# A change to a kernel

A Trainium2 kernel in Tile for eight cores. Each change is traced through the code before it is run; then its result is given, and at the end why.

## The inputs

From the reference program:

~~~python
kernel_name = 'mk_prb_d1_jaxref_r8_a4a056'
~~~

The reference program's inputs, by name, type and shape, before any split over the cores:

~~~text
L0_attn_residual: bfloat16 [32, 256, 128]
L0_attn_W_Q: bfloat16 [16, 128, 64]
L0_attn_W_K: bfloat16 [16, 128, 64]
L0_attn_W_V: bfloat16 [16, 128, 64]
L0_attn_W_O: bfloat16 [1024, 128]
L0_attn_b_Q: bfloat16 [16, 64]
L0_attn_b_K: bfloat16 [16, 64]
L0_attn_b_V: bfloat16 [16, 64]
L0_attn_b_O: bfloat16 [128]
L0_ffn_Wq: bfloat16 [128, 128]
L0_ffn_routers: bfloat16 [255, 128]
L0_ffn_leaf_keys: bfloat16 [256, 128]
L0_ffn_leaf_values: bfloat16 [256, 128]
L0_ffn_Wout_w: bfloat16 [128, 128]
L0_ffn_Wout_b: bfloat16 [128]
~~~

## The kernel

This version passes the check below.

~~~python
import numpy as np
import concourse.tile as tile
from concourse import bass, mybir
from concourse.libnrt import get_dma_mask_from_physical, logical_to_physical_core_id
F32 = mybir.dt.float32
BF = mybir.dt.bfloat16
ALU = mybir.AluOpType
ACTF = mybir.ActivationFunctionType
ET = mybir.EngineType
NB = 4
NT = 8
NG = 8
def input_shard_spec():
    return {"L0_attn_residual": (("core_a", "core_b", "hbm"), None, None)}
def kernel(tc, ins, outs):
    nc = tc.nc
    out = outs[0]
    x_d = ins["L0_attn_residual"]
    from contextlib import ExitStack
    st = ExitStack()
    with st:
        const = st.enter_context(tc.tile_pool(name="const", bufs=1))
        work = st.enter_context(tc.tile_pool(name="work", bufs=2))
        ps_s = st.enter_context(tc.tile_pool(name="ps_s", bufs=2, space=bass.MemoryType.PSUM))
        ps_m = st.enter_context(tc.tile_pool(name="ps_m", bufs=4, space=bass.MemoryType.PSUM))
        def misc(dt=F32):
            return ps_m.tile([128, 512 if dt == F32 else 1024], dt, name="m", tag="m")
        x_sb = const.tile([128, NT, 128], BF, name="x_sb")
        xv = x_d.rearrange("b (s p) m -> p (b s) m", p=128)
        wq = const.tile([128, 16, 64], BF, name="wq")
        wk = const.tile([128, 16, 64], BF, name="wk")
        wv = const.tile([128, 16, 64], BF, name="wv")
        wo = const.tile([128, NG, 128], BF, name="wo")
        bias_in = const.tile([24, 128], BF, name="bias_in")
        rout = const.tile([128, 2, 128], BF, name="rout")
        fwq = const.tile([128, 128], BF, name="fwq")
        lv_in = const.tile([128, 2, 128], BF, name="lv_in")
        wout_in = const.tile([128, 128], BF, name="wout_in")
        brow = const.tile([1, 2, 128], BF, name="brow")
        wqd = ins["L0_attn_W_Q"].rearrange("h m d -> m h d")
        wkd = ins["L0_attn_W_K"].rearrange("h m d -> m h d")
        wvd = ins["L0_attn_W_V"].rearrange("h m d -> m h d")
        r_d = ins["L0_ffn_routers"]
        def bload(eng, i, n):
            eng.dma_start(out=bias_in[8 * i:8 * i + 8, :], in_=ins[n].rearrange("(g t) d -> g (t d)", t=2))
        nc.vector.memset(rout[:, 1, :], 0.0)
        nc.sync.dma_start(out=x_sb[:, 0:2, :], in_=xv[:, 0:2, :])
        bload(nc.scalar, 0, "L0_attn_b_Q")
        bload(nc.scalar, 1, "L0_attn_b_K")
        bload(nc.scalar, 2, "L0_attn_b_V")
        nc.sync.dma_start(out=wq[:, 0:8, :], in_=wqd[:, 0:8, :])
        nc.scalar.dma_start(out=wk[:, 0:8, :], in_=wkd[:, 0:8, :])
        nc.sync.dma_start(out=wv[:, 0:8, :], in_=wvd[:, 0:8, :])
        nc.sync.dma_start(out=wv[:, 8:16, :], in_=wvd[:, 8:16, :])
        nc.sync.dma_start(out=x_sb[:, 2:4, :], in_=xv[:, 2:4, :])
        nc.sync.dma_start(out=wq[:, 8:16, :], in_=wqd[:, 8:16, :])
        nc.sync.dma_start(out=wk[:, 8:16, :], in_=wkd[:, 8:16, :])
        nc.sync.dma_start(out=rout[:, 0, :], in_=r_d[0:128, :])
        nc.sync.dma_start(out=rout[0:127, 1, :], in_=r_d[128:255, :])
        nc.sync.dma_start(out=fwq[:], in_=ins["L0_ffn_Wq"][:, :])
        nc.sync.dma_start(out=lv_in[:], in_=ins["L0_ffn_leaf_values"].rearrange("(i two) d -> i two d", two=2))
        nc.sync.dma_start(out=wout_in[:], in_=ins["L0_ffn_Wout_w"][:, :])
        nc.sync.dma_start(out=wo[:], in_=ins["L0_attn_W_O"].rearrange("(g p) m -> p g m", p=128))
        nc.sync.dma_start(out=brow[:, 0, :], in_=ins["L0_attn_b_O"][:].unsqueeze(0))
        nc.sync.dma_start(out=brow[:, 1, :], in_=ins["L0_ffn_Wout_b"][:].unsqueeze(0))
        nc.sync.dma_start(out=x_sb[:, 4:8, :], in_=xv[:, 4:8, :])
        ident = const.tile([128, 128], BF, name="ident")
        nc.gpsimd.memset(ident[:], 0.0)
        nc.gpsimd.affine_select(out=ident[:], in_=ident[:], pattern=[[-1, 128]],
                                compare_op=ALU.not_equal, fill=1.0, base=0, channel_multiplier=1)
        ones = const.tile([128, 512], BF, name="ones")
        nc.vector.memset(ones[:], 1.0)
        v_sb = const.tile([128, NT, 16, 65], BF, name="v_sb")
        nc.vector.memset(v_sb[:, :, :, 64:65], 1.0)
        mhalf = const.tile([128, 2], F32, name="mhalf")
        nc.vector.memset(mhalf[:], -0.5)
        def warm(n):
            for _ in range(n):
                pm = misc()
                nc.tensor.matmul(pm[:], ones[:, 0:128], ones[:], start=True, stop=True)
        xn = const.tile([128, NT, 128], BF, name="xn")
        xnT = const.tile([128, NT, 128], BF, name="xnT")
        stats = const.tile([128, NT, 6], F32, name="stats")
        mv = const.tile([128, NT, 2], F32, name="mv")
        rstd = const.tile([128, NT], F32, name="rstd")
        def ln_stats(b):
            sl = slice(2 * b, 2 * b + 2)
            for t in range(2 * b, 2 * b + 2):
                nc.vector.bn_stats(out=stats[:, t, :], in_=x_sb[:, t, :])
            for t in range(2 * b, 2 * b + 2):
                nc.vector.bn_aggr(out=mv[:, t, :], in_=stats[:, t, :])
            nc.vector.tensor_scalar(out=rstd[:, sl], in0=mv[:, sl, 1], scalar1=1e-5, scalar2=None, op0=ALU.add)
            nc.gpsimd.tensor_tensor(out=rstd[:, sl], in0=rstd[:, sl], in1=mhalf[:], op=ALU.pow)
        def ln_norm(b):
            for t in range(2 * b, 2 * b + 2):
                nc.vector.tensor_scalar(out=xn[:, t, :], in0=x_sb[:, t, :], scalar1=mv[:, t, 0:1],
                                        scalar2=rstd[:, t:t + 1], op0=ALU.subtract, op1=ALU.mult)
        def ln_T(b):
            sl = slice(2 * b, 2 * b + 2)
            pt = misc(BF)
            for i, t in enumerate(range(2 * b, 2 * b + 2)):
                nc.tensor.transpose(pt[:, i * 128:(i + 1) * 128], xn[:, t, :], ident[:])
            nc.vector.tensor_copy(out=xnT[:, sl, :], in_=pt[:, 0:256].rearrange("p (t m) -> p t m", t=2))
        biasT = const.tile([128, 24], F32, name="biasT")
        bvT = const.tile([128, NG], BF, name="bvT")
        def prep_bias():
            pt = misc(BF)
            nc.tensor.transpose(pt[:, 0:24], bias_in[:], ident[0:24, 0:24])
            nc.vector.tensor_copy(out=biasT[:], in_=pt[:, 0:24])
            nc.vector.tensor_copy(out=bvT[:], in_=pt[:, 16:24])
        rT = const.tile([128, 256], BF, name="rT")
        RT = const.tile([128, 256], BF, name="RT")
        lwT = const.tile([128, 3, 128], BF, name="lwT")
        LV = const.tile([128, 2, 128], BF, name="LV")
        xc = const.tile([128, NT, 128], F32, name="xc")
        bsum = const.tile([128, 128], F32, name="bsum")
        def prep_r1():
            pt = misc(BF)
            for i in range(2):
                nc.tensor.transpose(pt[:, i * 128:(i + 1) * 128], rout[:, i, :], ident[:])
            nc.vector.tensor_copy(out=rT[:], in_=pt[:, 0:256])
        def prep_r2():
            pm = misc()
            nc.tensor.matmul(pm[:, 0:256], fwq[:], rT[:], start=True, stop=True)
            nc.scalar.copy(out=RT[:], in_=pm[:, 0:256])
        def prep_l1():
            pt = misc(BF)
            for i in range(2):
                nc.tensor.transpose(pt[:, i * 128:i * 128 + 128], lv_in[:, i, :], ident[:])
            nc.tensor.transpose(pt[:, 256:384], wout_in[:], ident[:])
            nc.vector.tensor_copy(out=lwT[:], in_=pt[:, 0:384].rearrange("p (t m) -> p t m", t=3))
        def prep_l2():
            nc.gpsimd.tensor_tensor(out=lwT[:, 1, :], in0=lwT[:, 1, :], in1=lwT[:, 0, :], op=ALU.subtract)
            pm = misc()
            for i in range(2):
                nc.tensor.matmul(pm[:, i * 128:i * 128 + 128], lwT[:, i, :], lwT[:, 2, :], start=True, stop=True)
            nc.scalar.copy(out=LV[:], in_=pm[:, 0:256].rearrange("p (t m) -> p t m", t=2))
        def prep_const():
            pm = misc()
            for g in range(NG):
                nc.tensor.matmul(pm[:, 0:128], bvT[:, g:g + 1].broadcast_to([128, 128]), wo[:, g, :],
                                 start=(g == 0), stop=False)
            nc.tensor.matmul(pm[:, 0:128], ones[0:1, 0:128], brow[:, 0, :], start=False, stop=False)
            nc.tensor.matmul(pm[:, 0:128], ones[0:1, 0:128], brow[:, 1, :], start=False, stop=True)
            nc.vector.tensor_copy(out=bsum[:], in_=pm[:, 0:128])
        def prep_xc(b):
            sl = slice(2 * b, 2 * b + 2)
            nc.gpsimd.tensor_tensor(out=xc[:, sl, :], in0=bsum[:].unsqueeze(1).broadcast_to([128, 2, 128]),
                                    in1=x_sb[:, sl, :], op=ALU.add)
        qkT = {}
        qkP = {}
        vP = {}
        sP = {}
        tP = {}
        def stage_qk(b, g):
            pm = misc()
            rhs = xnT[:, 2 * b:2 * b + 2, :]
            nc.tensor.matmul(pm[:, 0:256], wq[:, 2 * g:2 * g + 2, :], rhs, start=True, stop=True)
            nc.tensor.matmul(pm[:, 256:512], wk[:, 2 * g:2 * g + 2, :], rhs, start=True, stop=True)
            qkP[b, g] = pm
        def evac_qk(b, g):
            pm = qkP.pop((b, g))
            t = work.tile([128, 2, 256], BF, name="qkT", tag="qkT", bufs=6)
            bias = biasT[:, 0:16].rearrange("p (w g) -> p w g", w=2)[:, :, g:g + 1].broadcast_to([128, 2, 256])
            nc.vector.tensor_tensor(out=t[:], in0=pm[:].rearrange("p (w n) -> p w n", w=2), in1=bias, op=ALU.add)
            qkT[b, g] = t
        def stage_v(b, c):
            hf, t = c // 2, 2 * b + c % 2
            pm = misc()
            nc.tensor.matmul(pm[:], xnT[:, t, :], wv[:, 8 * hf:8 * hf + 8, :], start=True, stop=True)
            vP[b, c] = pm
        def evac_v(b, c):
            hf, t = c // 2, 2 * b + c % 2
            pm = vP.pop((b, c))
            nc.scalar.copy(out=v_sb[:, t, 8 * hf:8 * hf + 8, 0:64], in_=pm[:].rearrange("p (h d) -> p h d", h=8))
        pP = {}
        def stage_s(b, g):
            t = qkT.pop((b, g))
            s = ps_s.tile([128, 2, 512], F32, name="s", tag="s")
            for kt in range(2):
                for hd in range(2):
                    r = slice(64 * hd, 64 * hd + 64)
                    o = s[:, hd, 0:256] if kt == 0 else s[:, hd, 256:384]
                    nc.tensor.matmul(o, t[r, 1, kt * 128:kt * 128 + 128], t[r, 0, kt * 128:256], start=True, stop=True)
            sP[b, g] = s
        def stage_p(b, g):
            s = sP.pop((b, g))
            p = work.tile([128, 2, 3, 128], BF, name="p", tag="p", bufs=6)
            nc.scalar.activation(out=p[:].rearrange("p h c q -> p h (c q)"), in_=s[:, :, 0:384], func=ACTF.Exp, scale=0.125)
            nc.gpsimd.affine_select(out=p[:, :, 0:3:2, :], in_=p[:, :, 0:3:2, :], pattern=[[0, 2], [0, 2], [1, 128]],
                                    compare_op=ALU.is_ge, fill=0.0, base=0, channel_multiplier=-1)
            pP[b, g] = p
        oN = {}
        oP = {}
        def stage_o(b, g):
            o = misc()
            ov = o[:, 0:260].rearrange("p (t h c) -> p t h c", t=2, c=65)
            p = pP.pop((b, g))
            for hd in range(2):
                h = 2 * g + hd
                nc.tensor.matmul(ov[:, 0, hd, :], p[:, hd, 0, :], v_sb[:, 2 * b, h, :], start=True, stop=True)
                nc.tensor.matmul(ov[:, 1, hd, :], p[:, hd, 1, :], v_sb[:, 2 * b, h, :], start=True, stop=False)
                nc.tensor.matmul(ov[:, 1, hd, :], p[:, hd, 2, :], v_sb[:, 2 * b + 1, h, :], start=False, stop=True)
            oP[b, g] = ov
        def stage_n(b, gs):
            rs = {}
            for g in gs:
                rs[g] = work.tile([128, 2, 2], F32, name="r", tag="r", bufs=4)
                nc.vector.reciprocal(out=rs[g][:], in_=oP[b, g][:, :, :, 64])
            for g in gs:
                on = work.tile([128, 2, 2, 64], BF, name="on", tag="on", bufs=6)
                nc.vector.tensor_tensor(out=on[:], in0=oP.pop((b, g))[:, :, :, 0:64],
                                        in1=rs[g][:].unsqueeze(3).broadcast_to([128, 2, 2, 64]), op=ALU.mult)
                oN[b, g] = on
        oT = {}
        def stage_t(b, g4):
            if b not in oT:
                oT[b] = work.tile([128, NG, 2, 128], BF, name="oT", tag="oT", bufs=3)
            pt = misc(BF)
            for pr in range(2):
                on = oN.pop((b, 2 * g4 + pr))
                for t in range(2):
                    c = (2 * pr + t) * 128
                    nc.tensor.transpose(pt[:, c:c + 128], on[:, t, :, :], ident[:])
            tP[b, g4] = pt
        def evac_t(b, g4, eng):
            pt = tP.pop((b, g4))
            dst = oT[b][:, 2 * g4:2 * g4 + 2, :, :]
            src = pt[:, 0:512].rearrange("p (g t q) -> p g t q", g=2, t=2)
            if eng is nc.scalar:
                nc.scalar.copy(out=dst, in_=src)
            else:
                nc.vector.tensor_copy(out=dst, in_=src)
        gates = {}
        feat = {}
        def ffn_gate(hf, i):
            if hf not in gates:
                gates[hf] = work.tile([128, 4, 256], F32, name="gate", tag="gate", bufs=2)
            g = gates[hf]
            pm = misc()
            for j in range(2):
                nc.tensor.matmul(pm[:, j * 256:j * 256 + 256], xnT[:, 4 * hf + 2 * i + j, :], RT[:], start=True, stop=True)
            nc.scalar.activation(out=g[:, 2 * i:2 * i + 2, :], in_=pm[:].rearrange("p (t n) -> p t n", t=2),
                                 func=ACTF.Tanh, scale=0.5)
        def ffn_tree(hf):
            g = gates[hf]
            steps = []
            steps.append(lambda: nc.vector.tensor_scalar(out=g[:], in0=g[:], scalar1=0.5, scalar2=0.5, op0=ALU.mult, op1=ALU.add))
            lps = [work.tile([128, 4, 1 << l, 2], F32, name=f"lp{l}", tag=f"lp{l}", bufs=1) for l in range(6)]
            f = work.tile([128, 4, 2, 128], BF, name="feat", tag="feat", bufs=2)
            feat[hf] = f
            l0 = lps[0]
            steps.append(lambda: nc.gpsimd.tensor_copy(out=l0[:, :, :, 1], in_=g[:, :, 0:1]))
            steps.append(lambda: nc.gpsimd.tensor_scalar(out=l0[:, :, :, 0], in0=g[:, :, 0:1], scalar1=-1.0, scalar2=1.0,
                                                         op0=ALU.mult, op1=ALU.add))
            for l in range(1, 7):
                n = 1 << l
                cur = lps[l - 1][:].rearrange("p t n w -> p t (n w)")
                gl = g[:, :, n - 1:2 * n - 1]
                nx = lps[l][:] if l < 6 else f[:, :, 0, :].rearrange("p t (n w) -> p t n w", w=2)
                def mk(cur=cur, gl=gl, nx=nx):
                    nc.gpsimd.tensor_tensor(out=nx[:, :, :, 1], in0=cur, in1=gl, op=ALU.mult)
                def mk2(cur=cur, nx=nx):
                    nc.gpsimd.tensor_tensor(out=nx[:, :, :, 0], in0=cur, in1=nx[:, :, :, 1], op=ALU.subtract)
                steps += [mk, mk2]
            steps.append(lambda: nc.gpsimd.tensor_tensor(out=f[:, :, 1, :], in0=f[:, :, 0, :], in1=g[:, :, 127:255], op=ALU.mult))
            return steps
        fT = {}
        fP = {}
        def ffn_t(b):
            f = feat[b // 2]
            pt = misc(BF)
            for t in range(2):
                for w in range(2):
                    c = (2 * t + w) * 128
                    nc.tensor.transpose(pt[:, c:c + 128], f[:, 2 * (b % 2) + t, w, :], ident[:])
            fP[b] = pt
        def evac_f(b):
            pt = fP.pop(b)
            ft = work.tile([128, 2, 2, 128], BF, name="fT", tag="fT", bufs=2)
            nc.vector.tensor_copy(out=ft[:], in_=pt[:, 0:512].rearrange("p (t w q) -> p t w q", t=2, w=2))
            fT[b] = ft
        out_sb = const.tile([128, NT, 128], BF, name="out_sb")
        acc = {}
        def e_start(b, ng):
            acc[b] = [misc(), misc()] if b == NB - 1 else [misc()] * 2
            for t in range(2):
                o = acc[b][t][:, t * 128:t * 128 + 128]
                nc.tensor.matmul(o, fT[b][:, t, 0, :], LV[:, 0, :], start=True, stop=False)
                nc.tensor.matmul(o, fT[b][:, t, 1, :], LV[:, 1, :], start=False, stop=False)
                for g in range(ng):
                    nc.tensor.matmul(o, oT[b][:, g, t, :], wo[:, g, :], start=False, stop=(g == NG - 1))
        def e_finish(b, ng):
            for t in range(2):
                o = acc[b][t][:, t * 128:t * 128 + 128]
                for g in range(ng, NG):
                    nc.tensor.matmul(o, oT[b][:, g, t, :], wo[:, g, :], start=False, stop=(g == NG - 1))
            if b == NB - 1:
                for t in range(2):
                    nc.vector.tensor_tensor(out=out_sb[:, 2 * b + t, :], in0=acc[b][t][:, t * 128:t * 128 + 128],
                                            in1=xc[:, 2 * b + t, :], op=ALU.add)
            else:
                sl = slice(2 * b, 2 * b + 2)
                nc.vector.tensor_tensor(out=out_sb[:, sl, :], in0=acc[b][0][:, 0:256].rearrange("p (t m) -> p t m", t=2),
                                        in1=xc[:, sl, :], op=ALU.add)
        recv = const.tile([128, 7, NT, 128], BF, name="recv")
        cc = st.enter_context(tc.collective(replica_groups=[list(range(8))], shared_outs=[recv[:]], sems=4))
        ov = out.rearrange("(r b) (s p) m -> r b p s m", r=8, p=128)
        def nmask(src_l, dst_l):
            return bin(get_dma_mask_from_physical(logical_to_physical_core_id(src_l), logical_to_physical_core_id(dst_l))).count("1")
        def send(b):
            sl = slice(2 * b, 2 * b + 2)
            nc.sync.dma_start(out=ov[0, b], in_=out_sb[:, sl, :])
            for arm in tc.SwitchCoreId([ET.Pool, ET.SP], n=128):
                rank = arm.logical % 8
                root = logical_to_physical_core_id(arm.logical - rank)
                if rank == 0:
                    if b == 0:
                        cc.wait_entry_barrier(synchronizes=[recv[:]])
                    cc.wait_inc(cc.sems[b], sum(nmask(arm.logical + r, arm.logical) for r in range(1, 8)),
                                acquire=[recv[:, :, sl, :]])
                    for r in range(1, 8):
                        nc.sync.dma_start(out=ov[r, b], in_=recv[:, r - 1, sl, :])
                else:
                    mask = get_dma_mask_from_physical(logical_to_physical_core_id(arm.logical), root)
                    cc.remote_dma(recv[:, rank - 1, sl, :], out_sb[:, sl, :], remote_sem=cc.sems[b],
                                  pid=root % 8, routing_id=arm.pa.rid, dma_engine_mask=mask)
        NU = 4 * NB
        extra = {}
        def at(i, *fs):
            extra.setdefault(i, []).extend(fs)
        trees = {}
        def tree(hf, lo, hi):
            if hf not in trees:
                trees[hf] = ffn_tree(hf)
            for f in trees[hf][lo:hi]:
                f()
        def ft(b):
            ffn_t(b)
            evac_f(b)
        def e_all(b):
            e_start(b, NG)
            e_finish(b, NG)
        at(-1, lambda: ln_stats(1))
        at(0, lambda: ln_norm(1), lambda: ln_T(1))
        at(1, prep_r1, prep_l1)
        at(2, prep_r2, prep_l2, lambda: ln_stats(2))
        at(3, lambda: ln_norm(2), lambda: ffn_gate(0, 0), lambda: ln_T(2), prep_const)
        at(4, lambda: ffn_gate(0, 1), lambda: tree(0, 0, 3), lambda: ln_stats(3))
        at(5, lambda: tree(0, 3, 9), lambda: ln_norm(3), lambda: ln_T(3))
        at(6, lambda: tree(0, 9, 11), lambda: ffn_gate(1, 0))
        at(7, lambda: tree(0, 11, 13), lambda: ffn_gate(1, 1), lambda: prep_xc(0))
        at(8, lambda: tree(0, 13, 16), lambda: tree(1, 0, 3))
        at(9, lambda: tree(1, 3, 7), lambda: ft(0))
        at(10, lambda: tree(1, 7, 10), lambda: e_all(0), lambda: prep_xc(1))
        at(11, lambda: tree(1, 10, 12), lambda: ft(1))
        at(12, lambda: tree(1, 12, 14), lambda: e_all(1), lambda: prep_xc(2), lambda: send(0))
        at(13, lambda: tree(1, 14, 16), lambda: prep_xc(3))
        at(14, lambda: send(1), lambda: ft(2))
        at(15, lambda: e_all(2), lambda: ft(3), lambda: e_start(3, 6))
        at(16, lambda: send(2), lambda: e_finish(3, 6), lambda: send(3))
        ORDER = 's0 s1 e0 e1 q0 q1 Q0 Q1 v V o0 o1 n t T x'
        def tok(i, k):
            n = int(k[1]) if len(k) > 1 and k[1].isdigit() else 0
            off = {"s": 1, "e": 1, "q": 2, "Q": 2, "o": 0, "n": 0, "t": -1, "T": -1, "v": 3, "V": 3, "x": 0}[k[0]]
            if k == "x":
                for f in extra.get(i, ()):
                    f()
                return
            u = i + off - (1 if k[-1] == "-" else 0)
            if not 0 <= u < NU:
                return
            b, g4 = divmod(u, 4)
            g = 2 * g4 + n
            if k[0] == "s":
                stage_s(b, g)
            elif k[0] == "e":
                stage_p(b, g)
            elif k[0] == "q":
                stage_qk(b, g)
            elif k[0] == "Q":
                evac_qk(b, g)
            elif k[0] == "o":
                stage_o(b, g)
            elif k[0] == "n":
                stage_n(b, (2 * g4, 2 * g4 + 1))
            elif k[0] == "t":
                stage_t(b, g4)
            elif k[0] == "T":
                evac_t(b, g4, nc.scalar if g4 % 2 == 0 and u < NU - 1 else nc.vector)
            elif k[0] == "v" and b > 0:
                stage_v(b, g4)
            elif k[0] == "V" and b > 0:
                evac_v(b, g4)
        with tc.manual_schedule(engines={ET.PE, ET.Activation, ET.DVE, ET.Pool}):
            ln_stats(0)
            ln_norm(0)
            warm(8)
            ln_T(0)
            prep_bias()
            for i in range(-2, NU + 1):
                for k in ORDER.split():
                    tok(i, k)
                    if i == NU and k == "t" and "T-" in ORDER:
                        tok(i, "T")
                if i == -2:
                    for c in range(4):
                        stage_v(0, c)
                        evac_v(0, c)
~~~

## The check

Each version is built for the chip and then run in the instruction-level simulator with its race detector on. The run must end, and the outputs must be finite and agree with the reference within bounds. A version can fail by a data race, a semaphore race, a deadlock, NaN or inf, wrong values, a read of memory that it has not written, or a refusal by the build. The simulator fills memory that was never written with NaN and refuses most reads of bytes that still belong to an earlier tile. Tile gives a tile its slot at its first write; tiles of one tag take their slots in the order in which the code first writes them, while other ready work may be reordered; a deadlock over slots is found when the kernel is built.

## Change 1, to the kernel above

~~~diff
--- before.py
+++ after.py
@@ -359,7 +359,7 @@
         at(14, lambda: send(1), lambda: ft(2))
         at(15, lambda: e_all(2), lambda: ft(3), lambda: e_start(3, 6))
         at(16, lambda: send(2), lambda: e_finish(3, 6), lambda: send(3))
-        ORDER = 's0 s1 e0 e1 q0 q1 Q0 Q1 v V o0 o1 n t T x'
+        ORDER = 's0 e0 q0 Q0 q1 Q1 s1 e1 v V t T o0 o1 n x'
         def tok(i, k):
             n = int(k[1]) if len(k) > 1 and k[1].isdigit() else 0
             off = {"s": 1, "e": 1, "q": 2, "Q": 2, "o": 0, "n": 0, "t": -1, "T": -1, "v": 3, "V": 3, "x": 0}[k[0]]
~~~

### Trace

1. There is one hunk, the string `ORDER`. Old: s0 s1 e0 e1 q0 q1 Q0 Q1 v V o0 o1 n t T x. New: s0 e0 q0 Q0 q1 Q1 s1 e1 v V t T o0 o1 n x. It touches the trace order of `ps_s` tag s, `ps_m` tag m, and the `work` tags qkT, p, r, on and oT. No shape, operand, index or semaphore call is altered, and the same 16 tokens are present.

2. Token parsing. `n = int(k[1])` still sees digits for s, e, q, Q and o. No token ends in "-", so `u = i + off`. "T-" is absent, so the special branch at `i == NU` stays silent, and "T" itself runs at i=16 with u=15.

3. Does every dictionary pop find its key? At i=-2, q0/Q0/q1/Q1 have u=0 and fill `qkT[0,0]` and `qkT[0,1]`; s and e have u=-1 and return. At i=-1, s0 pops `qkT[0,0]`, e0 pops that `sP`, q/Q fill u=1 (g=2,3), then s1 pops `qkT[0,1]` and e1 follows. At i=0, o0 and o1 pop `pP[0,0]` and `pP[0,1]`, made at i=-1. All keys exist.

4. The moved t/T now stands before o and n. Does t read `oN` before n creates it? t has offset -1: at i=1, u=0, and it pops `oN[0,0]` and `oN[0,1]`, which n wrote at i=0. At i=7, u=6 (b=1, g4=2) pops g=4,5, written at i=6. At i=16, u=15 pops (3,6) and (3,7), written at i=15. The one-trip distance covers the move.

5. Do consumers in x see `oT`? `e_all(0)` at i=10 needs u=0..3, whose T tokens ran at i=1..4. `e_all(2)` at i=15 needs u=8..11, complete at i=12. `e_start(3, 6)` at i=15 reads g=0..5, that is u=12..14; T of u=14 runs at i=15 ahead of x. `e_finish(3, 6)` at i=16 reads g=6,7 from u=15, copied by T at i=16 before x.

6. Slots of tag m, four banks. q0 holds one and Q0 frees it; q1/Q1, v/V and t/T likewise; o0 and o1 hold two until n. In x, the helpers each hold one until their evacuation. `e_start(3, 6)` holds two across the trip boundary; at i=16 s, q, v and o fall out of range, so t takes a third. The maximum is three of four. In trace order each allocation finds a slot whose users all stand earlier, so the listed engine orders form no cycle here.

7. Slots of tag s, two of two banks each: one tile lives at a time between s and e, so the count is lower than before. Tag qkT, six: at trip i two from u=i+1 exist, s0 takes one, Q0 and Q1 add two, giving three. Tag p, six: two of u=i plus e0 and e1 of u=i+1 make four, and o0/o1 drop two. Tag on, six: t empties the two before n makes two. Tag r, four: two per n. Tag oT, three: b=3 first writes at i=13, after `e_all(0)` at i=10. All fit.

8. PSUM neighbours. `stage_s` uses row halves 0:64 and 64:128. Could separated s0 and s1 place two row tiles in one bank? The Trainium skill on PSUM says different row tiles must not write one bank at once. `s[:, hd, ...]` is 512 fp32 per hd, 2 KiB, so hd 0 and hd 1 have separate banks. The new neighbours q write tag m, in other banks. The order inside the function is untouched.

9. Accumulation. The same page says `first_mm` clears bits over the whole bank. No open group gains an interloper: the `start=False` matmul in `stage_o` follows its start directly, and `acc[3]` uses two separate tiles, with t at i=16 taking a third bank.

10. Data for q and v. q of u=4 runs at i=2 and v of u=4 at i=1; both need `ln_T(1)`, traced in x at i=0. `stage_o` at i=4 needs heads 0–3 of tiles 2 and 3, from V at i=1 and i=2. For b=0, v runs after the i=-2 trip, before o at i=0.

11. Semaphores: `send` remains in x, last in the trip, so Pool and SP keep the order of sends 0..3, and each uses its own `cc.sems[b]`.

12. Weighing: the riskiest new access is t reading `on` ahead of the same trip's n, and offset -1 closes it. The slot counts stay within every limit. The forecast is a pass.

Verdict before the run: it passes the check (chance of passing: 95 in 100).

### Result

The version passed the check.

## Why change 1 passed

A near version read memory that it had not written, or went out of bounds:

~~~text
concourse.bass_interp.WorkerFailure: Worker process crashed during simulation: 2 (exit code 1), 3 (exit code 1), 5 (exit code 1), 6 (exit code 1), 8 (exit code 1)
Worker 2 raised RuntimeError: Attempt to read data for sbuf tensor oT_1478 (id: 175) accessed memory that's potentially conflicting with
- oT_357 (line 218, id: 58)
(The other workers' errors are in this exception's `raised`, and on stderr.)
~~~

From that version to this one:

~~~diff
--- before.py
+++ after.py
@@ -360,5 +360,5 @@
         at(15, lambda: e_all(2), lambda: ft(3), lambda: e_start(3, 6))
         at(16, lambda: send(2), lambda: e_finish(3, 6), lambda: send(3))
-        ORDER = 's0 s1 e0 e1 V- T- q0 q1 Q0 Q1 o0 o1 n t v x'
+        ORDER = 's0 e0 q0 Q0 q1 Q1 s1 e1 v V t T o0 o1 n x'
         def tok(i, k):
             n = int(k[1]) if len(k) > 1 and k[1].isdigit() else 0
~~~

The place most easily broken is `e_start(3, 6)`, traced in `x` at i=15. Its matmuls read `oT[3]` for g=0..5, which the `evac_t` calls of u=12, 13 and 14 write. `"T": -1` puts u=14 at i=15, and `T` stands before `x` in the new `ORDER`, so g=4,5 are written just ahead of the read.

The near version had `T-`, and `u = i + off - (1 if k[-1] == "-" else 0)` turns that into u=i-2. Its i=15 trip evacuated only u=13, leaving g=4,5 of `oT[3]` unwritten. The `T-` for u=14 came at i=16, after the read; the special branch for the last `t` at `i == NU` covers only u=15.

Tag oT has `bufs=3`, so the fourth tile, b=3, takes over an earlier tile's slot. That fits the message: reading `oT_1478` met bytes "potentially conflicting with" `oT_357`. The message names the tiles but not the reader. With three slots only the b=3 tile can meet an earlier one, so `oT_1478` is `oT[3]`. Only `e_start` and `e_finish` read it, and `e_finish` at i=16 comes after every copy, so the reader is the `e_start` matmul. `oT_357` is likely the b=0 tile.

The deciding rule comes from the check's text: most reads of bytes still belonging to an earlier tile are refused. The trip arithmetic comes from the code. `t` moving ahead of `o0 o1 n` costs nothing, since it pops `oN` entries made one trip earlier.

The trace in hindsight. Step 5 decided it: "T of u=14 runs at i=15 ahead of x" is the fact whose absence broke the near version. Step 12 instead ranked t reading `on` as the riskiest access; that read is safe by one trip, while the `oT[3]` read has no trip to spare. The recounts hold: three of four m tiles, three qkT, four p, two on, and the b=3 oT first written at i=13. The pass settles, for the build and the simulator, the slot and deadlock doubts of steps 6 and 7. It does not settle the row-tile question of step 8 for a chip, which rests on the separate banks of `hd`.

To carry over. When the token order of a software pipeline like this one is changed, compute the trip in which each evacuation runs and compare it with the earliest partial consumer, here `e_start(3, 6)`, not only with the full consumers such as `e_all`.
